# A change to a kernel

A Trainium2 kernel in raw Bass for eight cores. Each change is traced through the code before it is run; then its result is given, and at the end why.

## The inputs

From the reference program:

~~~python
kernel_name = 'mk_seq_postln_d1_jaxref_1024_1f0ce2'
~~~

The reference program's inputs, by name, type and shape, before any split over the cores:

~~~text
L0_attn_x: float32 [4, 4096, 1024]
L0_attn_W_in: float32 [1024, 1024]
L0_attn_b_in: float32 [1024]
L0_attn_B_mat: float32 [1024, 16]
L0_attn_C_mat: float32 [16, 1024]
L0_attn_W_B: float32 [1024, 1024]
L0_attn_b_B: float32 [1024]
L0_attn_W_D: float32 [1024, 1024]
L0_attn_b_D: float32 [1024]
L0_attn_W_out: float32 [1024, 1024]
L0_attn_b_out: float32 [1024]
L0_attn_W_ig: float32 [1024, 16]
L0_attn_b_ig: float32 [16]
L0_attn_W_fg: float32 [1024, 16]
L0_attn_b_fg: float32 [16]
L0_attn_gamma: float32 [1024]
L0_attn_beta: float32 [1024]
L0_ffn_w1: float32 [4096, 1024]
L0_ffn_conv_w: float32 [4096, 1, 3]
L0_ffn_conv_b: float32 [4096]
L0_ffn_w2: float32 [1024, 4096]
~~~

## The kernel

This version passes the check below. Parts that the changes do not touch are left out, as marked.

~~~python
import contextlib
import numpy as np
import ml_dtypes
import concourse.bass as bass
import concourse.mybir as mybir
from concourse.bass_utils import run_bass_kernel_spmd
F32 = mybir.dt.float32
BF16 = mybir.dt.bfloat16
I16 = mybir.dt.int16
F8 = mybir.dt.float8e4
AF = mybir.ActivationFunctionType
OP = mybir.AluOpType
AX = mybir.AxisListType.X
B, T, H, S, DH = 4, 4096, 1024, 16, 4096
EXT = T // 2 + 4
EXTP = 2176
EPS = 1e-5
NT = (EXT + 127) // 128
GM = 80
AW = 256
AWM = EXT - 7 * AW
NAG = 8
SW = 4 * AWM
RS = 5
NU = 32
NPRE = 8
GW = 256
NG = (T // 2) // GW
HW = GW + 2
NP = 16
RING = 48
MXP = 4
DQP = 10
QUANT_AT = {5: 0, 6: 1, 8: 2, 9: 3, 11: 4, 12: 5, 14: 6, 15: 7}
NSTEP = NP * (NG + 2) + 3
RQW = 384
def agroup(g):
    g0 = g * AW
    g1 = EXT if g == NAG - 1 else g0 + AW
    return g0, g1 - g0
def tile_group(t):
    g = min(t // 2, NAG - 1)
    return g, t - 2 * g
def tile_rows(t):
    return min(EXT, (t + 1) * 128) - t * 128
def group_tiles(g):
    return range(2 * g, 2 * g + 2) if g < NAG - 1 else range(2 * g, NT)
def tern_at(slot):
    k = slot - 16
# ... lines 50 to 71 stand in the diff
            s.append(tern_at(slot))
    return s
STREAM = build_stream()
# ... lines 75 to 91 stand in the diff
    def din(name, shape, dt=F32):
        return nc.dram_tensor(name, shape, dt, kind="ExternalInput").ap()
    x_tm = din("x_tm", [EXT, H])
    xo_fm = din("xo_fm", [NAG * 2 * 128, SW])
    xq_fm = din("xq_fm", [NPRE * 2 * 128, SW])
    W_in = din("W_in", [H, H])
    W_D = din("W_D", [H, H])
    W_out = din("W_out", [H, H])
# ... lines 100 to 115 left out
    qmask = din("qmask", [128, NT])
# ... lines 117 to 124 left out
    root = contextlib.ExitStack()
    st_b = contextlib.ExitStack()
    st_c = contextlib.ExitStack()
    def psum(stack, name, shape):
        return stack.enter_context(nc.psum_tensor(name, shape, F32))
# ... lines 130 to 134 left out
    off = (nc.sbuf_base + 31) // 32 * 32
    for reg, size in SIZES.items():
        start[reg] = fill[reg] = off
        off += size
# ... lines 139 to 148 left out
    dqcols = at("small", "dqcols", [128, NT])
# ... lines 150 to 155 left out
    s_qmask = at("small", "s_qmask", [128, NT])
    s_qm127 = at("small", "s_qm127", [128, NT])
# ... lines 158 to 161 left out
    tacc = at("small", "tacc", [128, 2 * NU])
# ... lines 163 to 172 left out
    for reg, n in (("win", "Win"), ("wdx", "WD"), ("wout", "Wout")):
        W_hi.append(at(reg, n + "_hi", [128, 8 * H], BF16))
        W_lo.append(at(reg, n + "_lo", [128, 8 * H], BF16))
    X_hi = [at("wdx", f"X_hi{i}", [128, 8 * AWM], BF16) for i in range(2)]
    X_lo = [at("wdx", f"X_lo{i}", [128, 8 * AWM], BF16) for i in range(2)]
# ... lines 178 to 180 left out
    pB_h = at("mid", "pB_h", [128, 8 * AWM], BF16)
    pB_l = at("mid", "pB_l", [128, 8 * AWM], BF16)
    yf = [at("mid", f"yf{i}", [128, AWM]) for i in range(2)]
    CA = at("mid", "CA", [81, H], BF16)
# ... lines 185 to 191 left out
    zS = [at("z", f"zS{i}", [128, 8 * AWM]) for i in range(2)]
# ... lines 193 to 199 left out
    ps_a = psum(st_b, "ps_a", [128, 2048])
    ps_tr = psum(st_b, "ps_tr", [128, 1024])
    ps_g = [psum(st_b, f"ps_g{i}", [128, 512]) for i in range(2)]
    st_b.close()
# ... lines 204 to 210 left out
    hpre = [at("stream", f"hpre{i}", [128, 2 * HW]) for i in range(2)]
# ... lines 212 to 215 left out
    hq_b = [at("mid", "hq_b0", [128, 32 * GW], BF16), at("z", "hq_b1", [128, 32 * GW], BF16)]
    hq_i = [at("mid", f"hq_i{i}", [128, 4 * GW], I16) for i in range(2)]
    dqs = [at("mid", f"dqs{i}", [128, HW]) for i in range(2)]
    o_t = [at("ladder", f"o_t{i}", [128, H]) for i in range(2)]
    sq_t = at("ladder", "sq_t", [128, H], BF16)
    ps_m1 = [psum(st_c, f"ps_m1_{i}", [128, 1024]) for i in range(2)]
    ps_o = psum(st_c, "ps_o", [128, 1024])
# ... lines 223 to 228 stand in the diff
    st_ld = [sem(f"st_ld{i}") for i in range(RS)]
    st_free = [sem(f"st_free{i}") for i in range(RS)]
    setup_v = sem("setup_v")
    ca_hi = sem("ca_hi")
    gt_mm = sem("gt_mm")
    gt_ev = sem("gt_ev")
    gt_tr = sem("gt_tr")
# ... lines 236 to 251 left out
    attn_mm = sem("attn_mm")
    xp_ev = sem("xp_ev")
    xp_hi = sem("xp_hi")
    xp_lo = sem("xp_lo")
    y_ev = sem("y_ev")
    y_hi = sem("y_hi")
    y_lo = sem("y_lo")
    z_ev = sem("z_ev")
# ... lines 260 to 273 left out
    dq_cp = sem("dq_cp")
# ... lines 275 to 279 left out
    h_ev = sem("h_ev")
# ... lines 281 to 301 left out
    def wait_loaded(eng, *item):
        i = PLACE[item]
        eng.wait_ge(st_ld[i % RS], 16 * (i // RS + 1))
    def wait_used(eng, *item):
        i = PLACE[item]
        eng.wait_ge(st_free[i % RS], i // RS + 1)
    def buf(*item):
        return stream[PLACE[item] % RS]
    def freed(*item):
        return st_free[PLACE[item] % RS]
# ... lines 312 to 325 stand in the diff
        eng.wait_ge(lad_g, LG * NT)
        eng.wait_ge(r1_st, 16 * NT)
        eng.wait_ge(r1q_st, 16 * (NT + 1))
    def x_index(kind, g, h):
        if kind == "xq":
            return 2 + 2 * g + h
        return h if g == 0 else 16 + 2 * g + h
# ... lines 333 to 338 left out
    def sp_tern_store(sp, w, i):
        k = (w - 1) * NU + i
# ... lines 341 to 354 left out
    def sp_stage_b(sp):
        lag = RS + 2
        for n in range(len(STREAM) + lag):
# ... lines 358 to 361 left out
            if n < len(STREAM):
# ... lines 363 to 365 left out
                if kind in ("xo", "xq"):
                    r0 = (2 * a + b) * 128
                    src = (xo_fm if kind == "xo" else xq_fm)[r0:r0 + 128, :]
# ... lines 369 to 378 left out
    def sp_group_r1q(sp, g):
        a0 = g * GW
        if g >= 2:
            sp.wait_ge(m1_mm, NP * (g - 1))
# ... lines 383 to 387 left out
    def sp_stage_c(sp):
        for i in range(4):
            sp.wait_ge(tb_st[i], 16 * NU // 4)
# ... lines 391 to 399 left out
        for i in range(4):
            sp.wait_ge(tb_st[i], 16 * 2 * NU // 4)
# ... lines 402 to 406 left out
        for L in range(1, NG + 2):
            g2 = L - 2
# ... lines 409 to 415 left out
            if L + 1 < NG:
                sp_group_r1q(sp, L + 1)
# ... lines 418 to 421 left out
        for i in range(2):
            sp.wait_ge(out_st[i], 16 * NG)
    def pe_fold_b(pe, c):
        wait_loaded(pe, "bt", 0, c)
        for nh in range(2):
            mm = pe.matmul(ps_tr[0:S, nh * 512:(nh + 1) * 512], bmt[:, c * S:(c + 1) * S],
                           buf("bt", 0, c)[:, nh * 512:(nh + 1) * 512],
                           start=(c == 0), stop=(c == 7))
        mm.then_inc(freed("bt", 0, c), 1)
    def pe_fold_rest(pe):
# ... lines 432 to 436 left out
        pe_chunk(pe, 5)
# ... lines 438 to 441 left out
        for c in range(8):
            mm = pe.matmul(ps_g[1][0:S, 1:2], bmt[:, c * S:(c + 1) * S], bbc[:, c:c + 1],
                           start=(c == 0), stop=(c == 7))
        mm.then_inc(bias_mm, 1)
        for c in range(8):
            wait_loaded(pe, "it", 0, c)
            for nh in range(2):
                mm = pe.matmul(ps_tr[0:GM, nh * 512:(nh + 1) * 512],
# ... lines 450 to 452 left out
            mm.then_inc(freed("it", 0, c), 1)
            if c in (2, 5):
                pe_chunk(pe, 6 + c // 3)
# ... lines 456 to 461 left out
    def pe_gates(pe, kind, g):
        n, bank, _ = gate_item(kind, g)
        slot = g % 2 if kind == "xo" else (g + 1) % 2
        w = agroup(g)[1] if kind == "xo" else AW
        o = ps_g[bank][0:GM, 0:w]
        if n == 0:
            pe.wait_ge(wg_lo, 1)
            pe.wait_ge(bias_v, 2)
        last = n - 2 if n <= NPRE else n - 1
        if last >= 0:
            pe.wait_ge(gate_sg, 2 * (last + 1))
            pe.wait_ge(gate_u, last + 1)
        for c in range(8):
            if c % 4 == 0:
                pe.wait_ge(x_hi, x_index(kind, g, c // 4) + 1)
                wait_used(pe, kind, g, c // 4)
            sh = WG_hi[:, c * GM:(c + 1) * GM]
            slo = WG_lo[:, c * GM:(c + 1) * GM]
            mh = X_hi[slot][:, c * AWM:c * AWM + w]
            ml = X_lo[slot][:, c * AWM:c * AWM + w]
            pe.matmul(o, sh, mh, start=(c == 0), stop=False)
            pe.matmul(o, slo, mh, start=False, stop=False)
            mm = pe.matmul(o, sh, ml, start=False, stop=(c == 7))
        mm.then_inc(gate_mm, 1)
    def pe_transposes(pe, t):
        g, si = tile_group(t)
        uw = tile_rows(t)
        pe.wait_ge(z_ev, 8 * (g + 1))
        if t >= 1:
            pe.wait_ge(lad_v, LV * (t - 1) + 4)
        for m in range(8):
            c0 = m * AWM + si * 128
            tr = pe.transpose(ps_tr[0:uw, m * 128:(m + 1) * 128],
# ... lines 495 to 506 stand in the diff
                if g == 0:
                    wait_used(pe, "w", ph, k)
                if ph == 0 and k % 4 == 0:
                    pe.wait_ge(x_hi, x_index("xo", g, k // 4) + 1)
                    wait_used(pe, "xo", g, k // 4)
                elif ph > 0:
                    pe.wait_ge((xp_lo, y_lo)[ph - 1], g * 8 + k + 1)
            mh = src_h[:, k * AWM:k * AWM + w]
            ml = src_l[:, k * AWM:k * AWM + w]
            pe.matmul(od, W_hi[ph][:, wc:wc + 128], mh, start=(k == 0), stop=False)
            pe.matmul(od, W_hi[ph][:, wc:wc + 128], ml, start=False, stop=False)
            mm = pe.matmul(od, W_lo[ph][:, wc:wc + 128], mh,
                           start=False, stop=(k == 7 and ph != 1))
        if ph == 1:
            if m == 0:
                pe.wait_ge(hs_lo, g + 1)
                pe.wait_ge(ca_hi, 4)
            mm = pe.matmul(od, CA[:, m * 128:(m + 1) * 128], hsA[g % 2][:, 0:w],
                           start=False, stop=True)
        mm.then_inc(attn_mm, 1)
    def pe_stage_b(pe):
        pe_chunk(pe, 0)
        pe.wait_ge(c_early, 16 * NEARLY)
        for c in range(8):
            pe_fold_b(pe, c)
            if c in (1, 3, 5):
                pe_chunk(pe, (c + 1) // 2)
        pe.nop().then_inc(gt_mm, 1)
        pe_chunk(pe, 4)
        pe.wait_ge(c_mid, 16 * NMID)
        pe_fold_rest(pe)
# ... lines 538 to 550 stand in the diff
                          ).then_inc(fin_mm, 1)
    def pe_m2(pe, g, j):
        si, r = divmod(j, 64)
        nh, c = divmod(r, 32)
        tn = 2 * g + si
        if j < 32 and c % 4 == 0:
            pe.wait_ge(q_cast, 8 * g + c // 4 + 1)
# ... lines 558 to 561 left out
        mm = pe.matmul(ps_o[:, nh * 512:(nh + 1) * 512],
                       hq_b[g % 2][:, c * GW + si * 128:c * GW + si * 128 + 128],
                       w2q[:, c * H + nh * 512:c * H + nh * 512 + 512],
                       start=(c == 0), stop=(c == 31))
        if c == 31:
            mm.then_inc(m2_mm, 1)
    def pe_m1(pe, L, p):
# ... lines 569 to 574 stand in the diff
            pe.wait_ge(w1_ld[p // 4], 16)
# ... lines 576 to 588 stand in the diff
            o = (t - 2 * g) * 128 + c0 - 1
            mm = pe.matmul(ps_t[:, o:o + c1 - c0],
                           dqcols[:, t:t + 1].to_broadcast([128, 128]), s_idf[:, c0:c1],
# ... lines 592 to 598 stand in the diff
        pe_dq(pe, 0)
# ... lines 600 to 607 stand in the diff
                for j in range(8 * p, 8 * p + 8):
                    pe_m2(pe, g2, j)
            if p == MXP + 1 and 0 <= q < NG:
                pe.wait_ge(mx_v, 3 * q + 2)
                if q >= 1:
                    pe.wait_ge(q_v, 8 * q)
                for si in range(2):
                    mm = pe.matmul(ps_s[:, si * 128:(si + 1) * 128],
                                   acol[q % 2][:, 4 + si:5 + si].to_broadcast([128, 128]),
                                   s_idf[:], start=True, stop=True)
# ... lines 618 to 625 stand in the diff
                for si in range(2):
                    tr = pe.transpose(ps_t[:, si * 128:(si + 1) * 128],
                                      rmax[:, si * 128:(si + 1) * 128], s_idf[:])
                tr.then_inc(mx_tr, 1)
    def dve_lo_stream(v, kind, g, h):
        slot = g % 2 if kind == "xo" else (g + 1) % 2
        s_ = slice(h * SW, (h + 1) * SW)
        v.wait_ge(x_hi, x_index(kind, g, h) + 1)
        v.tensor_sub(X_lo[slot][:, s_], buf(kind, g, h)[:], X_hi[slot][:, s_]
                     ).then_inc(freed(kind, g, h), 1)
    def dve_lo_weight(v, wi, c):
        s_ = slice(c * H, (c + 1) * H)
        v.wait_ge(w_hi, wi * 8 + c + 1)
        v.tensor_sub(W_lo[wi][:, s_], buf("w", wi, c)[:, 0:H], W_hi[wi][:, s_]
                     ).then_inc(freed("w", wi, c), 1)
    def dve_u(v, kind, g):
        n, bank, st = gate_item(kind, g)
        w = agroup(g)[1] if kind == "xo" else AW
        u = gs[st][64:80, AWM:AWM + w]
        v.wait_ge(gate_sg, 2 * n + 2)
        if kind == "xq" and g >= 2:
            v.wait_ge(scan_v, scan_index("xq", g - 2) + 1)
        if kind == "xo" and g >= 1:
            v.wait_ge(scan_v, scan_index("xo", g - 1) + 1)
        v.scalar_tensor_tensor(u, ps_g[bank][0:S, 0:w], bG[0:S, :], gs[st][32:48, 0:w],
                               OP.add, OP.mult).then_inc(gate_u, 1)
    def dve_scan(v, kind, g):
        n, bank, st = gate_item(kind, g)
        k = scan_index(kind, g)
        w = agroup(g)[1] if kind == "xo" else AW
        if kind == "xq" and g == 0:
            init = 0.0
        elif kind == "xo" and g == 0:
            init = hs0[:]
        else:
            pst = 1 + (g - 1) % 2 if kind == "xq" else gate_item("xo", g - 1)[2]
            pw = AW
            init = gs[pst][0:S, pw - 1:pw]
            v.wait_ge(scan_v, k)
        v.wait_ge(gate_u, n + 1)
        if kind == "xo" and g >= 2:
            v.wait_ge(hs_lo, g - 1)
        v.tensor_tensor_scan(gs[st][0:S, 0:w], gs[st][64:80, 0:w],
                             gs[st][64:80, AWM:AWM + w], init, OP.mult, OP.add
                             ).then_inc(scan_v, 1)
    def dve_hs_lo(v, g):
        w = agroup(g)[1]
        v.wait_ge(hs_hi, 2 * g + 2)
        v.tensor_sub(hsA[g % 2][32:48, 0:w], gs[g % 2][0:S, 0:w], hsA[g % 2][0:S, 0:w]
                     ).then_inc(hs_lo, 1)
    def dve_start(v):
# ... lines 677 to 681 left out
        for h in range(2):
            dve_lo_stream(v, "xo", 0, h)
# ... lines 684 to 697 left out
        for slot in range(5):
            dve_slot(v, slot)
# ... lines 700 to 702 left out
        dve_slot(v, 5)
# ... lines 704 to 707 left out
        for slot in (6, 7):
            dve_slot(v, slot)
# ... lines 710 to 714 left out
        for i in range(NPRE):
            dve_lo_stream(v, "xq", i, 0)
            if i == 0:
                dve_u(v, "xo", 0)
            else:
                dve_u(v, "xq", i - 1)
# ... lines 721 to 724 left out
                dve_scan(v, "xq", i - 1)
        dve_u(v, "xq", NPRE - 1)
        dve_scan(v, "xq", NPRE - 1)
# ... lines 728 to 733 left out
        dve_scan(v, "xo", 0)
        for c in range(8):
            if c == 4:
                dve_hs_lo(v, 0)
            dve_lo_weight(v, 1, c)
    def dve_tile(v, slot):
        t = tile_piece(slot, 1)
        if t is not None:
# ... lines 742 to 751 left out
        t = tile_piece(slot, 2)
        if t is not None:
# ... lines 754 to 759 left out
        t = tile_piece(slot, 3)
        if t is not None:
# ... lines 762 to 766 left out
        t = tile_piece(slot, 4)
        if t is not None:
# ... lines 769 to 776 left out
        t = tile_piece(slot, 7)
        if t is not None:
# ... lines 779 to 781 left out
        t = tile_piece(slot, 8)
        if t is not None:
# ... lines 784 to 786 left out
        t = tile_piece(slot, 9)
        if t is not None:
# ... lines 789 to 794 left out
    def dve_unit(v, slot):
        u = tern_at(slot - 1)
        if u and u[0] == "t2":
            k = (u[1] - 1) * NU + u[2]
            v.wait_ge(t2_sc, k + 1)
            if k >= 2:
                v.wait_ge(t2_cast, k - 1)
# ... lines 802 to 817 stand in the diff
            v.tensor_reduce(tsum[:], tacc[:].rearrange("p (c t) -> p c t", c=2), AX, OP.add
                            ).then_inc(fin_v, 1)
        if slot == FIN_SLOT + 1:
            v.wait_ge(fin_mm, 1)
            v.tensor_scalar(s_mean[:], ps_g[1][:, 0:2], 1.0 / (H * DH), 1e-5, OP.mult,
                            OP.max).then_inc(fin_v, 1)
            v.wait_ge(fin_v, 2)
# ... lines 825 to 835 stand in the diff
            if g >= 2 and m == 0:
                v.wait_ge(tr_pe, 2 * (g - 1))
            v.tensor_scalar(zS[g % 2][:, s_], od, s_binc[:, m:m + 1], None, OP.add
# ... lines 839 to 853 stand in the diff
            v.wait_ge(attn_mm, slot + 1)
# ... lines 855 to 866 stand in the diff
        for i in range(2):
            m = 2 * p + i
            k = 2 * n + i
            h = hpre[n % 2][:, i * HW:(i + 1) * HW]
            sa = sc_a[n % 2][:, i * GW:(i + 1) * GW]
            v.wait_ge(conv_a, k + 1)
            v.scalar_tensor_tensor(sa, h[:, 0:GW], s_cw[:, m:m + 1], sa, OP.mult, OP.add
                                   ).then_inc(conv_c, 1)
        for i in range(2):
            m = 2 * p + i
            k = 2 * n + i
            h = hpre[n % 2][:, i * HW:(i + 1) * HW]
# ... lines 879 to 882 left out
    def dve_evict(v, L, p):
        n = NP * L + p
        v.wait_ge(m1_mm, n + 1)
        if p == 0:
            v.wait_ge(dq_cp, L + 1)
        if n >= 2:
            v.wait_ge(conv_a, 2 * (n - 1))
# ... lines 890 to 896 stand in the diff
        ac = acol[q % 2]
        v.wait_ge(mx_tr, q + 1)
        v.tensor_reduce(ac[:, 0:2], ps_t[:, 0:GW].rearrange("p (c t) -> p c t", c=2),
                        AX, OP.max).then_inc(mx_v, 1)
        v.wait_ge(mx_v, 3 * q + 1)
        v.reciprocal(ac[:, 2:4], ac[:, 0:2]).then_inc(cw_v, 1)
        v.wait_ge(cw_v, 2 + q)
# ... lines 904 to 906 left out
    def dve_quant(v, q, j):
# ... lines 908 to 913 left out
        v.wait_ge(conv_s, NP * q + 2 * j + 2)
# ... lines 915 to 919 left out
    def dve_max(v, L, p):
        n = NP * L + p
        v.wait_ge(h_abs, n + 1)
        c = (NP + 1) * L + p
        if p == 0:
            if L >= 1:
# ... lines 926 to 932 left out
        if p == NP - 1:
            v.wait_ge(h_max, c + 1)
            if L >= 1:
                v.wait_ge(mx_tr, L)
            v.tensor_tensor(rmax[:], rmax2[:, 0:GW], rmax2[:, GW:2 * GW], op=OP.max
                            ).then_inc(h_max, 1)
    def dve_o_half(v, tn, nh):
        g, si = divmod(tn, 2)
        s_ = slice(nh * 512, (nh + 1) * 512)
        v.wait_ge(m2_mm, 2 * tn + nh + 1)
        if nh == 0:
            v.wait_ge(r1g_ld[tn % 2], 16 * (tn // 2 + 1))
            if tn >= 2:
                v.wait_ge(o_nrm, tn - 1)
        v.scalar_tensor_tensor(o_t[tn % 2][:, s_], ps_o[:, s_], acol[g % 2][:, 6 + si:7 + si],
                               o_t[tn % 2][:, s_], OP.mult, OP.add,
# ... lines 949 to 955 stand in the diff
        v.tensor_scalar(s_cw[:, 0:96], s_convw[:, 0:96], s_mean[:, 0:1], None, OP.mult
                        ).then_inc(cw_v, 1)
        v.wait_ge(cw_v, 1)
        for i in range(NSTEP):
            L, p = divmod(i, NP)
            q = L - 1
            if p == MXP + 1 and 0 <= q < NG:
# ... lines 963 to 968 stand in the diff
                dve_conv(v, i - 1)
            if 2 <= i <= NP * NG + 1:
                dve_max(v, *divmod(i - 2, NP))
            k = (i - 4) // 4 - 2 * NP // 4
# ... lines 973 to 979 stand in the diff
        wait_loaded(a, kind, g, h)
        if kind == "xq" and g == 1:
            a.wait_ge(attn_mm, 8)
            a.wait_ge(gate_mm, 1)
        elif kind == "xq" and g >= 2:
            a.wait_ge(gate_mm, gate_item("xq", g - 2)[0] + 1)
# ... lines 986 to 992 stand in the diff
        a.activation(W_hi[wi][:, c * H:(c + 1) * H], buf("w", wi, c)[:, 0:H], AF.Copy
                     ).then_inc(w_hi, 1)
    def act_gates(a, kind, g):
        n, bank, st = gate_item(kind, g)
        w = agroup(g)[1] if kind == "xo" else AW
        a.wait_ge(gate_mm, n + 1)
        if kind == "xq" and g >= 2:
            a.wait_ge(scan_v, scan_index("xq", g - 2) + 1)
        if kind == "xo" and g >= 1:
            a.wait_ge(scan_v, scan_index("xo", g - 1))
        for r in (slice(32, 48), slice(64, 80)):
            a.activation(gs[st][r, 0:w], ps_g[bank][r, 0:w], AF.Sigmoid, bias=bG[r, :]
                         ).then_inc(gate_sg, 1)
    def act_hs_hi(a, g):
# ... lines 1007 to 1013 stand in the diff
    def act_xtm_load(a, t):
        if t >= 1:
            a.wait_ge(lad_v, LV * (t - 1) + 5)
        else:
            a.wait_ge(ca_hi, 4)
        e = tile_rows(t)
        a.dma_start(out=xtm[0:e, :], in_=x_tm[t * 128:t * 128 + e, :]).then_inc(xtm_ld, 16)
    def act_start(a):
        for dst, src in ((s_binc, b_in_cols), (bmt, B_cols), (wigt, ig_cols), (wfgt, fg_cols)):
            a.dma_start(out=dst[:], in_=src[:]).then_inc(c_early, 16)
        act_hi_stream(a, "xo", 0, 0)
        act_hi_stream(a, "xo", 0, 1)
# ... lines 1026 to 1028 left out
        a.activation(CA[0:32, :], xtm[0:32, :], AF.Copy).then_inc(ca_hi, 1)
        a.activation(CA[32:64, :], xtm[32:64, :], AF.Copy).then_inc(ca_hi, 1)
        a.activation(t_s[64:81, :].bitcast(BF16)[:, 0:H], xtm[64:81, :], AF.Copy
                     ).then_inc(ca_hi, 1)
        for slot in range(4):
# ... lines 1034 to 1037 left out
        a.activation(t_s[0:S, :], ps_tr[0:S, :], AF.Copy).then_inc(gt_ev, 1)
        for slot in range(4, 8):
# ... lines 1040 to 1042 left out
        a.activation(t_s[0:GM, :], ps_tr[0:GM, :], AF.Copy).then_inc(wgt_ev, 1)
        a.wait_ge(wgt_tr, 1)
        a.activation(WG_hi[:].rearrange("p (c t) -> p c t", c=2),
                     ps_tr[:].rearrange("p (c t) -> p c t", c=2)[:, :, 0:4 * GM], AF.Copy
                     ).then_inc(wg_hi, 1)
        for i in range(NPRE):
            act_hi_stream(a, "xq", i, 0)
            act_hi_stream(a, "xq", i, 1)
            if i == 0:
                act_gates(a, "xo", 0)
            else:
                act_gates(a, "xq", i - 1)
        act_gates(a, "xq", NPRE - 1)
        for c in range(8):
            if c == 4:
                act_hs_hi(a, 0)
            act_hi_weight(a, 1, c)
    def act_tile(a, slot):
        t = tile_piece(slot, 4)
        if t is not None and t + 1 < NT:
            act_xtm_load(a, t + 1)
        t = tile_piece(slot, 6)
        if t is not None:
            e = tile_rows(t)
            a.wait_ge(lad_g, LG * t + 6)
            if t >= 1:
                a.wait_ge(r1_st, 16 * t)
            a.activation(ab[0:e, :], t_s[0:e, :], AF.Abs, bias=lc[0:e, 4:5]
                         ).then_inc(lad_a, 1)
        t = tile_piece(slot, 8)
        if t is not None:
            e = tile_rows(t)
            a.wait_ge(lad_v, LV * t + 9)
            a.wait_ge(lad_g, LG * t + 7)
            a.activation(ab[0:e, :], t_s[0:e, :], AF.Identity, bias=lc[0:e, 5:6],
                         scale=lc[0:e, 3:4]).then_inc(lad_a, 1)
            a.wait_ge(lad_a, LA * t + 2)
            a.dma_start(out=r1_hbm[t * 128:t * 128 + e, :], in_=ab[0:e, :]
                        ).then_inc(r1_st, 16)
        t = tile_piece(slot, 10)
        if t is not None:
            e = tile_rows(t)
            a.wait_ge(lad_v, LV * t + 11)
            a.wait_ge(r1q_st, 16 * (t + 1))
            a.activation(q_b[0:e, :], q_i[0:e, :], AF.Copy).then_inc(lad_a, 1)
            a.wait_ge(lad_a, LA * (t + 1))
# ... lines 1089 to 1103 stand in the diff
        if u:
            k = (u[1] - 1) * NU + u[2]
            wait_loaded(a, *u)
            d = buf(*u)[:, 0:1024]
            if u[0] == "t1":
                a.activation(d, d, AF.Abs, accum_out=tacc[:, k:k + 1]).then_inc(freed(*u), 1)
            else:
                if k == 0:
                    a.wait_ge(fin_v, 3)
                a.activation(d, d, AF.Identity, scale=trec[:, u[1] - 1:u[1]]
# ... lines 1114 to 1127 stand in the diff
            if c >= 2:
# ... lines 1129 to 1142 stand in the diff
        a.wait_ge(h_ev, n + 1)
        if n >= 2:
            a.wait_ge(conv_s, n - 1)
        for i in range(2):
            m = 2 * p + i
            a.activation(sc_a[n % 2][:, i * GW:(i + 1) * GW],
                         hpre[n % 2][:, i * HW + 1:i * HW + 1 + GW], AF.Identity,
                         bias=s_convb[:, m:m + 1], scale=s_cw[:, 32 + m:33 + m]
                         ).then_inc(conv_a, 1)
# ... lines 1152 to 1157 stand in the diff
        a.activation(hact[:, c0:c0 + 2 * GW], sc_a[n % 2][:], AF.Silu).then_inc(conv_s, 1)
        a.wait_ge(conv_s, n + 1)
        if n >= 2:
            a.wait_ge(h_max, (NP + 1) * ((n - 2) // NP) + (n - 2) % NP + 1)
        a.activation(habs[n % 2][:], hact[:, c0:c0 + 2 * GW], AF.Abs).then_inc(h_abs, 1)
    def act_cast(a, q, j):
        J = 8 * q + j
# ... lines 1165 to 1167 left out
        a.activation(hq_b[q % 2][:, j * 1024:(j + 1) * 1024], hq_i[J % 2][:], AF.Copy
# ... lines 1169 to 1176 left out
        a.wait_ge(o_col, OC * (tn + 1))
        a.activation(o_t[tn % 2][:], o_t[tn % 2][:], AF.Identity, bias=tcl[tn % 2][:, 9:10],
                     scale=tcl[tn % 2][:, 8:9]).then_inc(o_nrm, 1)
    def act_dq(a, g):
        a.wait_ge(dq_mm, g + 1)
        if g >= 2:
            a.wait_ge(h_ev, NP * (g - 1))
# ... lines 1184 to 1197 stand in the diff
                act_silu(a, i - 1)
            if p in QUANT_AT and 0 <= q < NG:
                act_cast(a, q, QUANT_AT[p])
            tn = (i - 9) // 8 - 2 * NP // 8
            if i % 8 == 1 and 0 <= tn < 2 * NG:
                act_o_square(a, tn)
# ... lines 1204 to 1213 stand in the diff
        slot = g % 2 if kind == "xo" else (g + 1) % 2
        s_ = slice(h * SW, (h + 1) * SW)
        gp.wait_ge(x_hi, x_index(kind, g, h) + 1)
        gp.tensor_sub(X_lo[slot][:, s_], buf(kind, g, h)[:], X_hi[slot][:, s_]
                      ).then_inc(freed(kind, g, h), 1)
    def pool_tile(gp, slot):
        t = tile_piece(slot, 0)
        if t is not None:
# ... lines 1222 to 1225 left out
        t = tile_piece(slot, 2)
        if t is not None:
# ... lines 1228 to 1234 left out
        t = tile_piece(slot, 5)
        if t is not None:
# ... lines 1237 to 1248 left out
        t = tile_piece(slot, 7)
        if t is not None:
# ... lines 1251 to 1260 left out
        t = tile_piece(slot, 8)
        if t is not None:
            e, b = tile_rows(t), LG * t
            gp.wait_ge(lad_v, LV * t + 10)
            gp.tensor_tensor(lc[0:e, 10:11], lc[0:e, 9:10], lc[0:e, 3:4], op=OP.mult
                             ).then_inc(lad_g, 1)
            gp.wait_ge(lad_g, b + 11)
            gp.tensor_tensor(lc[0:e, 11:12], lc[0:e, 10:11], s_qm127[0:e, t:t + 1],
                             op=OP.mult).then_inc(lad_g, 1)
    def pool_stage_b(gp):
        for i in range(NPRE):
# ... lines 1272 to 1278 stand in the diff
                k = (u[1] - 1) * NU + u[2]
                wait_used(gp, *u)
                if k >= 4:
                    gp.wait_ge(tb_st[k % 4], 16 * (k // 4))
# ... lines 1283 to 1288 stand in the diff
            if tn >= 2:
                gp.wait_ge(o_nrm, tn - 1)
            gp.tensor_tensor(c[:, 3:4], c[:, 0:1], c[:, 1:2], op=OP.add).then_inc(o_col, 1)
            gp.wait_ge(o_col, b + 1)
            gp.tensor_scalar(c[:, 4:5], c[:, 3:4], -1.0 / H, None, OP.mult
                             ).then_inc(o_col, 1)
            gp.wait_ge(o_col, b + 2)
# ... lines 1296 to 1328 left out
    root.close()
# ... lines 1330 to 1335 left out
def make_in_maps(inputs):
# ... lines 1337 to 1394 left out
    for c in range(8):
        b, half = c // 2, c % 2
        s = half * 2048
        lo, hi = s - 2, s + 2048 + 2
        xe = np.zeros((EXT, H), f32)
        a, bb = max(0, lo), min(T, hi)
        xe[a - lo:bb - lo] = x[b, a:bb]
        qm = np.zeros((EXTP,), f32)
        qm[a - lo:bb - lo] = 1.0
        m = dict(shared)
        m["x_tm"] = xe
        m["xo_fm"] = halves(np.stack([xe[g * AW:g * AW + AWM] for g in range(NAG)]))
# ... lines 1407 to 1411 left out
        m["qmask"] = np.ascontiguousarray(qm.reshape(NT, 128).T)
        m["hsel"] = np.full((GM, 1), float(half), f32)
        in_maps.append(m)
# ... lines 1415 to 1424 left out
~~~

## The check

Each version is built for the chip and then run in the instruction-level simulator with its race detector on. The run must end, and the outputs must be finite and agree with the reference within bounds. A version can fail by a data race, a semaphore race, a deadlock, NaN or inf, wrong values, a read of memory that it has not written, or a refusal by the build. The simulator fills memory that was never written with NaN and refuses most reads of bytes that still belong to an earlier tile.

## Change 1, to the kernel above

~~~diff
--- before.py
+++ after.py
@@ -50,22 +50,38 @@
     if 0 <= k < 2 * NU:
         return "t1", 1 + k // NU, k % NU
     p, m = divmod(slot - T2_SLOT, 8)
-    k = 6 * p + m - 1
-    if p >= 0 and 1 <= m <= 6 and k < 2 * NU:
+    k = 7 * p + m - 3
+    if p >= 0 and m < 7 and 0 <= k < 2 * NU:
         return "t2", 1 + k // NU, k % NU
     return None
-T2_SLOT = 24 + 2 * NU
+T2_SLOT = 16 + 2 * NU
 FIN_SLOT = 16 + 2 * NU
+NSLOT = 24 * NAG
+TAIL = 24 * (NAG - 2)
+FS = NSLOT - 16
+def slot_chunk(slot):
+    if slot < TAIL:
+        return slot // 24, slot // 8 % 3, slot % 8
+    k = (slot - TAIL) // 8
+    return NAG - 2 + k % 2, k // 2, slot % 8
+def phase_end(g, ph):
+    if g < NAG - 2:
+        return 24 * g + 8 * (ph + 1)
+    return TAIL + 16 * ph + 8 * (g - NAG + 2) + 8
+XO_AT, GATE_AT = {}, {}
+for _g in range(1, NAG):
+    _x, _t = (24 * _g - 14, 24 * _g - 4) if _g < NAG - 1 else (TAIL + 1, TAIL + 12)
+    XO_AT[_x], XO_AT[_x + 2] = (_g, 0), (_g, 1)
+    GATE_AT[_t] = _g
 def build_stream():
     s = [("xo", 0, 0), ("xo", 0, 1)]
     s += [("w", 0, c) for c in range(8)]
     s += [("bt", 0, c) for c in range(8)] + [("it", 0, c) for c in range(8)]
     s += [("xq", i, h) for i in range(NPRE) for h in range(2)]
     s += [("w", 1, c) for c in range(8)]
-    for slot in range(8, 24 * NAG):
-        g, r = divmod(slot, 24)
-        if r in (10, 12) and g + 1 < NAG:
-            s.append(("xo", g + 1, (r - 10) // 2))
+    for slot in range(8, NSLOT):
+        if slot in XO_AT:
+            s.append(("xo",) + XO_AT[slot])
         if slot < 16:
             s.append(("w", 2, slot - 8))
         if tern_at(slot):
@@ -75,17 +91,13 @@
 PLACE = {item: i for i, item in enumerate(STREAM)}
 def unit_block(w, i):
     return ((i // 4) * 128, (i % 4) * 1024) if w == 1 else (i * 128, 0)
-TILE_SLOTS = {0: 0, 9: 1}
-def tile_piece(slot, off):
-    g, r = divmod(slot, 24)
-    if g < NAG:
-        for first, si in TILE_SLOTS.items():
-            if r - off == first and g >= 1:
-                return 2 * (g - 1) + si
-        return None
-    v = slot - 24 * NAG - off
-    return 2 * (NAG - 1) + v // 9 if v >= 0 and v % 9 == 0 and v // 9 < 3 else None
-NSLOT = 24 * NAG
+TILE_AT = {24 * (g + 1) + 9 * i: 2 * g + i for g in range(NAG - 2) for i in range(2)}
+TILE_AT.update({NSLOT - 8 + 9 * i: 2 * (NAG - 2) + i for i in range(NT - 2 * (NAG - 2))})
+def tile_piece(place, off):
+    return TILE_AT.get(place - off)
+def step_places(i):
+    return (FS + i,) if i < 8 else (FS + 2 * i - 8, FS + 2 * i - 7)
+LADDER_STEPS = 2 * NP
 LADDER_STEPS = 30
 def build_nc():
     nc = bass.Bass("TRN2", target_bir_lowering=False)
@@ -223,6 +235,10 @@
     ps_t = psum(st_c, "ps_t", [128, 512])
     ps_s = psum(st_c, "ps_s", [128, 512])
     st_c.close()
+    st_d = contextlib.ExitStack()
+    ps_below = psum(st_d, "ps_below", [128, 3072])
+    ps_ts = psum(st_d, "ps_ts", [128, 1024])
+    st_d.close()
     c_early = sem("c_early")
     c_mid = sem("c_mid")
     c_late = sem("c_late")
@@ -312,14 +328,23 @@
     def wait_slot(eng, n):
         if n < 4:
             return
-        g, r = divmod(n - 4, 24)
-        ph, m = divmod(r, 8)
+        g, ph, m = slot_chunk(n - 4 if n < FS + 2 else n - 2)
         eng.wait_ge((xp_ev, y_ev, z_ev)[ph], g * 8 + m + 1)
+    def attn_bank(slot):
+        return slot % 4 if slot < FS else slot % 2
+    def xp_bufs(g):
+        return (X_hi[0], X_lo[0]) if g == NAG - 1 else (pB_h, pB_l)
+    def y_bufs(g):
+        if g < NAG - 2:
+            return X_hi[g % 2], X_lo[g % 2]
+        return (X_hi[1], X_lo[1]) if g == NAG - 2 else (pB_h, pB_l)
+    def m1_bank(n):
+        return ps_ts if n < NP and n % 2 == 0 else ps_m1[n % 2]
     def wait_stream_done(eng):
         for item in STREAM[-RS:]:
             wait_used(eng, *item)
     def wait_attention(eng, ph):
-        eng.wait_ge(attn_mm, 24 * (NAG - 1) + 8 * (ph + 1))
+        eng.wait_ge(attn_mm, phase_end(NAG - 1, ph))
     def wait_ladder(eng):
         eng.wait_ge(lad_v, LV * NT)
         eng.wait_ge(lad_a, LA * NT)
@@ -495,12 +520,12 @@
                               zS[g % 2][:, c0:c0 + uw], s_idf[:])
         tr.then_inc(tr_pe, 1)
     def pe_chunk(pe, slot):
-        g, r = divmod(slot, 24)
-        ph, m = divmod(r, 8)
+        g, ph, m = slot_chunk(slot)
         g0, w = agroup(g)
-        od = ps_a[:, (slot % 4) * 512:(slot % 4) * 512 + w]
+        b = attn_bank(slot)
+        od = ps_a[:, b * 512:b * 512 + w]
         wait_slot(pe, slot)
-        src_h, src_l = (pB_h, pB_l) if ph == 1 else (X_hi[g % 2], X_lo[g % 2])
+        src_h, src_l = ((X_hi[g % 2], X_lo[g % 2]), xp_bufs(g), y_bufs(g))[ph]
         for k in range(8):
             wc = k * H + m * 128
             if m == 0:
@@ -538,13 +563,12 @@
         pe_gates(pe, "xo", 0)
         for i in range(NPRE):
             pe_gates(pe, "xq", i)
-        for slot in range(8, NSLOT):
+        for slot in range(8, FS):
             pe_chunk(pe, slot)
             if tile_piece(slot, 0) is not None:
                 pe_transposes(pe, tile_piece(slot, 0))
-            g, r = divmod(slot, 24)
-            if r == 20 and g + 1 < NAG:
-                pe_gates(pe, "xo", g + 1)
+            if slot in GATE_AT:
+                pe_gates(pe, "xo", GATE_AT[slot])
             if slot == FIN_SLOT:
                 pe.wait_ge(fin_v, 1)
                 pe.matmul(ps_g[1][:, 0:2], s_ones[:], tsum[:], start=True, stop=True
@@ -569,6 +593,12 @@
         n = NP * L + p
         if n >= 2:
             pe.wait_ge(h_ev, n - 1)
+        if n == 0:
+            pe.wait_ge(dq_cp, 1)
+        if n == 1:
+            pe.wait_ge(y_ev, 8 * NAG)
+        if n == NP:
+            pe.wait_ge(z_ev, 8 * NAG)
         if p == 0:
             pe.wait_ge(r1t_ld[L % 2], 128 * (L // 2 + 1))
         if L == 0 and p % 4 == 0:
@@ -576,13 +606,15 @@
         for i in range(2):
             m = 2 * p + i
             for c in range(8):
-                mm = pe.matmul(ps_m1[n % 2][:, i * 512:i * 512 + HW],
+                mm = pe.matmul(m1_bank(n)[:, i * 512:i * 512 + HW],
                                w1q[:, c * DH + m * 128:c * DH + m * 128 + 128],
                                r1qg[L % 2][:, c * RQW + 1:c * RQW + 1 + HW],
                                start=(c == 0), stop=(c == 7))
         mm.then_inc(m1_mm, 1)
     def pe_dq(pe, g):
         pe.wait_ge(lad_g, LG * (2 * g + 3))
+        if g == 1:
+            pe.wait_ge(h_ev, NP)
         if g >= 2:
             pe.wait_ge(mx_v, 3 * (g - 2) + 1)
         for t, c0, c1 in ((2 * g, 1, 128), (2 * g + 1, 0, 128), (2 * g + 2, 0, 3)):
@@ -592,7 +624,6 @@
                            start=True, stop=True)
         mm.then_inc(dq_mm, 1)
     def pe_stage_c(pe):
-        pe.wait_ge(z_ev, 8 * NAG)
         pe.wait_ge(gate_sg, 2 * (NPRE + NAG))
         pe.wait_ge(gate_u, NPRE + NAG)
         pe.wait_ge(fin_v, 2)
@@ -600,8 +631,12 @@
         for i in range(NP * (NG + 2)):
             L, p = divmod(i, NP)
             q, g2 = L - 1, L - 2
-            if tile_piece(NSLOT + i, 0) is not None:
-                pe_transposes(pe, tile_piece(NSLOT + i, 0))
+            if i < NP:
+                pe_chunk(pe, FS + i)
+            if i < LADDER_STEPS:
+                for place in step_places(i):
+                    if tile_piece(place, 0) is not None:
+                        pe_transposes(pe, tile_piece(place, 0))
             if i == 2 * NP:
                 pe.wait_ge(lad_v, LV * NT)
             if g2 >= 0:
@@ -618,8 +653,8 @@
                 mm.then_inc(s2_bc, 1)
             if L < NG:
                 pe_m1(pe, L, p)
-            if p == DQP and L + 1 < NG:
-                pe_dq(pe, L + 1)
+            if i == NP or L >= 1 and p == DQP and L + 1 < NG:
+                pe_dq(pe, 1 if i == NP else L + 1)
             if p == MXP and 0 <= q < NG:
                 pe.wait_ge(h_max, (NP + 1) * (q + 1))
                 pe.wait_ge(dq_cp, min(L, NG - 1) + 1)
@@ -802,16 +837,15 @@
             v.tensor_scalar(tk[k % 2][:], buf(*u)[:, 0:1024], 1.49, -1.49, OP.min, OP.max
                             ).then_inc(freed(*u), 1)
     def dve_beside(v, slot):
-        g, r = divmod(slot, 24)
-        if r in (11, 13) and g + 1 < NAG:
-            dve_lo_stream(v, "xo", g + 1, (r - 11) // 2)
+        if slot - 1 in XO_AT:
+            dve_lo_stream(v, "xo", *XO_AT[slot - 1])
         if 8 <= slot < 16:
             dve_lo_weight(v, 2, slot - 8)
-        if r == 22 and g + 1 < NAG:
-            dve_u(v, "xo", g + 1)
-            dve_scan(v, "xo", g + 1)
-        if r == 0 and 1 <= g < NAG:
-            dve_hs_lo(v, g)
+        if slot - 2 in GATE_AT:
+            dve_u(v, "xo", GATE_AT[slot - 2])
+            dve_scan(v, "xo", GATE_AT[slot - 2])
+        if slot - 4 in GATE_AT:
+            dve_hs_lo(v, GATE_AT[slot - 4])
         if slot == FIN_SLOT:
             for i in range(2 * NU - RS, 2 * NU):
                 wait_used(v, "t1", 1 + i // NU, i % NU)
@@ -825,11 +859,11 @@
             v.reciprocal(trec[:], s_mean[:]).then_inc(fin_v, 1)
         dve_tile(v, slot)
     def dve_slot(v, slot):
-        g, r = divmod(slot, 24)
-        ph, m = divmod(r, 8)
+        g, ph, m = slot_chunk(slot)
         g0, w = agroup(g)
         s_ = slice(m * AWM, m * AWM + w)
-        od = ps_a[:, (slot % 4) * 512:(slot % 4) * 512 + w]
+        b = attn_bank(slot)
+        od = ps_a[:, b * 512:b * 512 + w]
         c = g * 8 + m
         if ph == 0:
             v.wait_ge(attn_mm, slot + 1)
@@ -839,15 +873,16 @@
                             ).then_inc(xp_ev, 1)
             dve_unit(v, slot)
             v.wait_ge(xp_hi, c + 1)
-            v.tensor_sub(pB_l[:, s_], zS[g % 2][:, s_], pB_h[:, s_]).then_inc(xp_lo, 1)
+            hi, lo = xp_bufs(g)
+            v.tensor_sub(lo[:, s_], zS[g % 2][:, s_], hi[:, s_]).then_inc(xp_lo, 1)
             dve_beside(v, slot)
         elif ph == 1:
             dve_unit(v, slot)
             if m < 7:
                 dve_beside(v, slot)
             v.wait_ge(y_hi, c + 1)
-            v.tensor_sub(X_lo[g % 2][:, s_], yf[m % 2][:, 0:w], X_hi[g % 2][:, s_]
-                         ).then_inc(y_lo, 1)
+            hi, lo = y_bufs(g)
+            v.tensor_sub(lo[:, s_], yf[m % 2][:, 0:w], hi[:, s_]).then_inc(y_lo, 1)
             if m == 7:
                 dve_beside(v, slot)
         else:
@@ -855,12 +890,13 @@
             v.wait_ge(xp_ev, 8 * (g + 1))
             v.scalar_tensor_tensor(zS[g % 2][:, s_], od, s_boutc[:, m:m + 1],
                                    zS[g % 2][:, s_], OP.add, OP.add).then_inc(z_ev, 1)
-            dve_unit(v, slot)
-            dve_beside(v, slot)
+            if slot < FS:
+                dve_unit(v, slot)
+                dve_beside(v, slot)
     def dve_stage_b(v):
         dve_start(v)
         v.wait_ge(c_late, 16 * NLATE)
-        for slot in range(8, NSLOT):
+        for slot in range(8, FS):
             dve_slot(v, slot)
     def dve_conv(v, n):
         p = n % NP
@@ -890,7 +926,7 @@
             v.wait_ge(conv_d, 2 * (n - 1))
         v.scalar_tensor_tensor(
             hpre[n % 2][:].rearrange("p (c t) -> p c t", c=2),
-            ps_m1[n % 2][:].rearrange("p (c t) -> p c t", c=2)[:, :, 0:HW], 1.0,
+            m1_bank(n)[:].rearrange("p (c t) -> p c t", c=2)[:, :, 0:HW], 1.0,
             dqs[L % 2][:, None, :].to_broadcast([128, 2, HW]),
             OP.mult, OP.mult).then_inc(h_ev, 1)
     def dve_mx(v, q):
@@ -949,7 +985,7 @@
                                accum_out=tcl[tn % 2][:, nh:nh + 1]).then_inc(o_ev, 1)
     def dve_stage_c(v):
         wait_stream_done(v)
-        wait_attention(v, 2)
+        wait_attention(v, 1)
         v.wait_ge(t2_cast, 2 * NU)
         for i in range(4):
             v.wait_ge(tb_st[i], 16 * 2 * NU // 4)
@@ -963,6 +999,8 @@
                 dve_mx(v, q)
             if p in QUANT_AT and 0 <= q < NG:
                 dve_quant(v, q, QUANT_AT[p])
+            if i < NP:
+                dve_slot(v, FS + i)
             if i < NP * NG:
                 dve_evict(v, L, p)
             if 1 <= i <= NP * NG:
@@ -973,7 +1011,8 @@
             if i % 4 == 0 and 0 <= k < 4 * NG:
                 dve_o_half(v, k // 2, k % 2)
             if i < LADDER_STEPS:
-                dve_tile(v, NSLOT + i)
+                for place in step_places(i):
+                    dve_tile(v, place)
     def act_hi_stream(a, kind, g, h):
         slot = g % 2 if kind == "xo" else (g + 1) % 2
         s_ = slice(h * SW, (h + 1) * SW)
@@ -986,7 +1025,7 @@
         elif kind == "xo" and g == 1:
             a.wait_ge(gate_mm, gate_item("xq", 6)[0] + 1)
         elif kind == "xo" and g >= 2:
-            a.wait_ge(attn_mm, 24 * (g - 1))
+            a.wait_ge(attn_mm, phase_end(g - 2, 2))
         a.activation(X_hi[slot][:, s_], buf(kind, g, h)[:], AF.Copy).then_inc(x_hi, 1)
     def act_hi_weight(a, wi, c):
         wait_loaded(a, "w", wi, c)
@@ -1007,7 +1046,7 @@
         w = agroup(g)[1]
         a.wait_ge(scan_v, scan_index("xo", g) + 1)
         if g >= 2:
-            a.wait_ge(attn_mm, 24 * (g - 2) + 16)
+            a.wait_ge(attn_mm, phase_end(g - 2, 1))
         for r in (0, 64):
             a.activation(hsA[g % 2][r:r + S, 0:w], gs[g % 2][0:S, 0:w], AF.Copy
                          ).then_inc(hs_hi, 1)
@@ -1089,15 +1128,14 @@
             a.dma_start(out=r1q_hbm[t * 128:t * 128 + e, :], in_=q_b[0:e, :]
                         ).then_inc(r1q_st, 16)
     def act_beside(a, slot):
-        g, r = divmod(slot, 24)
-        if r in (10, 12) and g + 1 < NAG:
-            act_hi_stream(a, "xo", g + 1, (r - 10) // 2)
+        if slot in XO_AT:
+            act_hi_stream(a, "xo", *XO_AT[slot])
         if 8 <= slot < 16:
             act_hi_weight(a, 2, slot - 8)
-        if r == 21 and g + 1 < NAG:
-            act_gates(a, "xo", g + 1)
-        if r == 23 and g + 1 < NAG:
-            act_hs_hi(a, g + 1)
+        if slot - 1 in GATE_AT:
+            act_gates(a, "xo", GATE_AT[slot - 1])
+        if slot - 3 in GATE_AT:
+            act_hs_hi(a, GATE_AT[slot - 3])
         if slot == 20:
             act_xtm_load(a, 0)
         u = tern_at(slot)
@@ -1114,14 +1152,13 @@
                              ).then_inc(t2_sc, 1)
         act_tile(a, slot)
     def act_slot(a, slot):
-        g, r = divmod(slot, 24)
-        ph, m = divmod(r, 8)
+        g, ph, m = slot_chunk(slot)
         g0, w = agroup(g)
         s_ = slice(m * AWM, m * AWM + w)
         c = g * 8 + m
         if ph == 0:
             a.wait_ge(xp_ev, c + 1)
-            a.activation(pB_h[:, s_], zS[g % 2][:, s_], AF.Copy).then_inc(xp_hi, 1)
+            a.activation(xp_bufs(g)[0][:, s_], zS[g % 2][:, s_], AF.Copy).then_inc(xp_hi, 1)
         elif ph == 1:
             od = ps_a[:, (slot % 4) * 512:(slot % 4) * 512 + w]
             a.wait_ge(attn_mm, slot + 1)
@@ -1129,14 +1166,14 @@
                 a.wait_ge(y_lo, c - 1)
             a.activation(yf[m % 2][:, 0:w], od, AF.Tanh).then_inc(y_ev, 1)
             a.wait_ge(y_ev, c + 1)
-            a.activation(X_hi[g % 2][:, s_], yf[m % 2][:, 0:w], AF.Copy).then_inc(y_hi, 1)
+            a.activation(y_bufs(g)[0][:, s_], yf[m % 2][:, 0:w], AF.Copy).then_inc(y_hi, 1)
         act_beside(a, slot)
     def act_stage_b(a):
         act_start(a)
         a.wait_ge(pad_v, 1)
         a.dma_start(out=r1q_hbm[EXT:EXTP, :], in_=q_b[0:EXTP - EXT, :]
                     ).then_inc(r1q_st, 16)
-        for slot in range(8, NSLOT):
+        for slot in range(8, FS):
             act_slot(a, slot)
     def act_tap(a, n):
         p = n % NP
@@ -1152,6 +1189,8 @@
     def act_silu(a, n):
         c0 = (n % (RING // 2)) * 2 * GW
         a.wait_ge(conv_d, 2 * n + 2)
+        if n == NP:
+            wait_attention(a, 2)
         if n >= RING // 2:
             a.wait_ge(q_v, (n - RING // 2) // 2 + 1)
             a.wait_ge(h_abs, n - RING // 2 + 1)
@@ -1184,14 +1223,14 @@
         a.activation(dqs[g % 2][:], ps_t[:, 0:HW], AF.Copy).then_inc(dq_cp, 1)
     def act_stage_c(a):
         wait_stream_done(a)
-        wait_attention(a, 2)
+        wait_attention(a, 1)
         a.wait_ge(t2_cast, 2 * NU)
         a.wait_ge(cw_v, 1)
         for i in range(NSTEP):
             L, p = divmod(i, NP)
             q = L - 1
-            if i == 0:
-                act_dq(a, 0)
+            if i in (0, NP):
+                act_dq(a, i // NP)
             if i < NP * NG:
                 act_tap(a, i)
             if 1 <= i <= NP * NG:
@@ -1204,10 +1243,11 @@
             tn = (i - 10) // 8 - 2 * NP // 8
             if i % 8 == 2 and 0 <= tn < 2 * NG:
                 act_o_norm(a, tn)
-            if p == DQP + 1 and L + 1 < NG:
+            if L >= 1 and p == DQP + 1 and L + 1 < NG:
                 act_dq(a, L + 1)
             if i < LADDER_STEPS:
-                act_tile(a, NSLOT + i)
+                for place in step_places(i):
+                    act_tile(a, place)
             if i == LADDER_STEPS:
                 wait_ladder(a)
     def pool_lo_stream(gp, kind, g, h):
@@ -1272,7 +1312,7 @@
             pool_lo_stream(gp, "xq", i, 1)
         gp.wait_ge(setup_v, 5)
         gp.wait_ge(c_late, 16 * NLATE)
-        for slot in range(8, NSLOT + LADDER_STEPS):
+        for slot in range(8, FS):
             pool_tile(gp, slot)
             u = tern_at(slot - 1)
             if u and u[0] == "t2":
@@ -1283,6 +1323,9 @@
                 gp.tensor_copy(tb[k % 4][:], tk[k % 2][:], saturate=False
                                ).then_inc(t2_cast, 1)
     def pool_stage_c(gp):
+        for i in range(LADDER_STEPS):
+            for place in step_places(i):
+                pool_tile(gp, place)
         for tn in range(2 * NG):
             c, b = tcl[tn % 2], OC * tn
             gp.wait_ge(o_ev, 2 * tn + 2)
~~~

### Trace

**Step 1. The diff in order.**
- - `tern_at`, `T2_SLOT`: t2 units start at slot 83, seven per eight slots.
- `slot_chunk`, `phase_end`, `TAIL`, `FS`: groups 6 and 7 interleave by phase; the last 16 chunks move to stage C.
- `XO_AT`, `GATE_AT`, `build_stream`: places of the x loads and gates.
- `TILE_AT`, `tile_piece`, `step_places`, `LADDER_STEPS`: places of the ladder pieces.
- `ps_below`, `ps_ts`: a PSUM alias on the last two banks.
- `wait_slot`, `attn_bank`, `xp_bufs`, `y_bufs`, `m1_bank`, `wait_attention`: banks, operand buffers and counts.
- PE: chunks, gates, `pe_m1`, `pe_dq`, stage C order.
- - DVE, ACT: the same renames; stage C takes `dve_slot` and the ladder places of `step_places` per step.
- Pool: stage B stops at `FS`; the ladder opens stage C.

**Step 2. Constants.** EXT = 2052, NT = 17, AWM = 260, NSLOT = 192, TAIL = 144, FS = 176. Slots from 144: 144-151 g6 ph0, 152-159 g7 ph0, 160-167 g6 ph1, 168-175 g7 ph1, 176-183 g6 ph2, 184-191 g7 ph2. `phase_end(7, 1)` = 144+16+8+8 = 176 and `phase_end(7, 2)` = 192, which match.

**Step 3. Are attention banks reused safely at the switch from four banks to two?** Slot 176 uses bank 0, last held by slot 172; `wait_slot` uses n-4 = 172, since 176 < FS+2. Slot 177 waits on 173. Slot 178 uses bank 0 and waits on 176. Slot 191 waits on 189. `slot_chunk` maps each to the right event semaphore, and z_ev still counts groups in order. This closes.

**Step 4. The PSUM alias.** `st_b` holds ps_a in banks 0-3, ps_tr in 4-5, ps_g in 6-7. `st_c` holds ps_m1 in 0-1 and 2-3, ps_o in 4-5, ps_t in 6, ps_s in 7. ps_ts lies behind 3072 columns, so in banks 6-7.

m1 n=0 writes banks 6-7 after `pe.wait_ge(dq_cp, 1)`; the gates were drained by `gate_sg`, `gate_u` and `fin_v`. n=1 writes banks 2-3 after `y_ev` 64, when all ph1 evictions are done; later chunks use banks 0-1 only. n=2 waits h_ev 1. n=16 takes banks 0-1 after z_ev 64. `pe_dq(1)` writes bank 6 after h_ev 16, past the eviction of n=14. The Trainium skill (PSUM) warns that two engines on one bank and quadrant at once collide; these waits keep them apart.

**Step 5. Tail operand buffers.** Does g7's X' in X_hi[0] overwrite x of g6? g6 ph0 reads end at slot 151; the X' write of g7 follows attn_mm 153. TensorE matmuls complete in program order (Trainium skill, TensorE), so that holds. y of g6 goes to X_hi[1] after attn_mm 161; g7's ph0 ended at 159 and its gates at slot 156. y of g7 goes to pB after attn_mm 169; g6 ph1's reads of pB end at 167. The x of g7 waits `phase_end(5, 2)` = 144, after the last read of group 5's y in slot 1.

**Step 6. Gates and hs in the tail.** GATE_AT[156] = 7. ACT gates run at slot 157, DVE u and scan at 158, hs_hi at 159, hs_lo at 160. The first use is PE slot 168 through `hs_lo` 8. hs_hi waits attn_mm 136 for group 5. No cycle appears.

Can g7's zS[1] write at slot 152 stall? It waits tr_pe 12, so tile 11 at place 153. PE chunk 153 needs only eviction 149, and tile 11's transposes need tile 10's fourth `lad_v` increment, at place 146. Both precede DVE slot 152, so this closes.

**Step 7. t2 units.** k=0 gives p=0, m=3, slot 83, after the fin_v steps at 80 and 81. k=63 gives 7p+m = 66: p=9, m=3, slot 155. All lie below 176, so none falls off the shortened loops.

**Step 8. Ladder places.** `TILE_AT` for tiles 0-11: 24, 33, ..., 144, 153. For the rest, `NSLOT - 8 + 9 * i` with i in range(17-12): 184, 193, 202, 211, 220 for tiles 12-16. `step_places(0)` = (176,); `step_places(8)` = (184, 185); from step 8 on, step i covers 168+2i and 169+2i. Tile 12's transposes at step 8 need z_ev 56, given by slot 183 at step 7. Tile 14 at step 17 needs z_ev 64, given at step 15. The order is sound.

**Step 9. Does the ladder reach its end?** Tile 16 starts at 220; its pieces run to offset 10, place 230. That needs step 31: `step_places(31)` = (230, 231). The added line `LADDER_STEPS = 2 * NP` would give 32. The next line, an unchanged one, is `LADDER_STEPS = 30`, and module code runs in order. So the value is 30.

The last step is i = 29, with places (226, 227). Places 228, 229 and 230 are never visited, on PE, DVE, ACT or Pool. Tile 16 loses its pieces at offsets 8, 9 and 10. Other tiles are complete: tile 15 ends at 221.

Under the old layout the last tile began at 192+18 = 210 and ended at 220, while 30 steps reached 221. The old constant therefore fitted the old layout and not this one.

**Step 10. What waits for those pieces?** ACT's pieces at offsets 6, 8 and 10 each increment lad_a; `a.wait_ge(lad_a, LA * (t + 1))` follows the third, so LA counts three per tile. Tile 16 gives one of three.

`wait_ladder` waits `lad_a` for LA * NT and `r1_st` for 16 * NT = 272. The tile 16 store to r1_hbm sits in piece 8, so r1_st ends at 256. Pool's lad_g increments in piece 8 are lost too.

At i = 30 ACT executes `if i == LADDER_STEPS: wait_ladder(a)`. Only ACT itself could raise lad_a further, and no later ladder piece exists in its program. That wait never passes on any schedule.

**Step 11. The other engines.** PE at i == 32 executes `pe.wait_ge(lad_v, LV * NT)`. DVE's pieces 8 and 9 for tile 16 are absent; their bodies are left out, but ACT's piece 10 waits `LV * t + 11`, so lad_v is expected to grow past piece 8's count. DVE needs ACT's taps and SiLU beyond step 30, so it stops too. The final output waits in `sp_stage_c` are never met.

**Step 12. Is an earlier fault visible?** SBUF overlays of stage C (w1q, hact, dqs against pB and X buffers) depend on region sizes and SP lines left out. dqs follows 16384 bytes of hq_b0 and 4096 of hq_i in "mid", while pB takes only the first 8320 bytes if both start at the region's base. `act_silu` adds `wait_attention(a, 2)` at n = 16. No printed line shows a race.

**Step 13. Weighing.** The alias, bank and buffer changes close on their waits. The ladder's step count does not: 30 steps cover places to 227, while tile 16 needs 230. The forecast is a hang, first at ACT's `wait_ladder` at step 30, certain on every schedule. A race in the hidden overlays is only possible.

Verdict before the run: it deadlocks (chance of passing: 3 in 100).

### Result

The version deadlocked.

~~~text
DeadlockException: Deadlock detected!
simulate(): machine quiescent with 5 timeline(s) still parked — deadlock:
  Core 0: SP is stuck at I-730 (EventSemaphore, just after kernel.py:410): lad_v (Sem143) is 185 and must be >= 187. Everything found on this core that adds to it has run; DVE I-11961 (TensorReduce, kernel.py:816) is the last in program order.
  Core 0: PE is stuck at I-7221 (EventSemaphore, just before kernel.py:586): lad_v (Sem143) is 185 and must be >= 187. Everything found on this core that adds to it has run; DVE I-11961 (TensorReduce, kernel.py:816) is the last in program order.
  Core 0: ACT is stuck at I-15310 (EventSemaphore, just after kernel.py:1207): lad_v (Sem143) is 185 and must be >= 187. Everything found on this core that adds to it has run; DVE I-11961 (TensorReduce, kernel.py:816) is the last in program order.
  Core 0: PL is stuck at I-17198 (EventSemaphore, just before kernel.py:1334): o_ev (Sem182) is 0 and must be >= 2. DVE I-12079 (TensorScalarPtr, kernel.py:983) would add 1, but comes 81 instructions after I-11998, where DVE is stuck; 31 more instructions would add to it.
  Core 0: DVE is stuck at I-11998 (EventSemaphore, just after kernel.py:967): m1_mm (Sem168) is 32 and must be >= 33. PE I-7251 (Matmult, kernel.py:609) would add 1, but comes 30 instructions after I-7221, where PE is stuck; 95 more instructions would add to it.
~~~

## Trying a fix

Step 9 found this fault. The later `LADDER_STEPS = 30` overrides `2 * NP`, so tile 16 loses places 228 to 230. SP, PE and ACT therefore need `lad_v` 187 and find 185; DVE lacks `m1_mm` 33 behind PE, and Pool lacks `o_ev` 2 behind DVE. The repair must leave 32 steps in force.

~~~diff
--- before.py
+++ after.py
@@ -99,5 +99,4 @@
     return (FS + i,) if i < 8 else (FS + 2 * i - 8, FS + 2 * i - 7)
 LADDER_STEPS = 2 * NP
-LADDER_STEPS = 30
 def build_nc():
     nc = bass.Bass("TRN2", target_bir_lowering=False)
~~~

With 32 steps the last ones visit places 228 to 231, so tile 16's last piece at 230 runs on ACT, DVE and Pool. PE's wait at step 32 and ACT's `wait_ladder` at step 32 then follow every ladder piece, and the counts can reach 187. The new risk is small, since no printed wait inside the two extra steps depends on step 32. Races in the left-out overlays or SP loads, hidden so far by the deadlock, are the main remaining risk. Chance of passing: 85 in 100.

The patched version passed the check.

The run confirms the patch: the check passes with 32 ladder steps, though the patched version was not run on a chip. It cures the fault by restoring the missing work; it adds no wait and gives up no printed part of the change. One clause of the forecast is wrong: "tile 16's last piece at 230 runs on ACT, DVE and Pool". Of the printed offsets only ACT's reach 10; DVE's end at 9 and Pool's at 8.

## Why change 1 failed

The rule is from the code: a wait needs increments that some instruction makes, and of two module-level assignments the later one holds. In the first kernel 30 steps sufficed: the last tile began at 192 + 18 = 210 and ended at 220, while `NSLOT + i` reached 221. A chip would hang too, since the Trainium skill's hang page lists unsatisfiable semaphore waits as a cause (not run).

The trace in hindsight. The forecast was right, and by the real cause, which step 9 found.

Step 11 is right that DVE stops, but "DVE needs ACT's taps and SiLU beyond step 30, so it stops too" names a wait that DVE does not reach. DVE parks on `m1_mm`, which PE withholds at i = 32; its step 32 evicts before it asks for tap 31.

Step 10's `lad_a` count is right, but ACT parks on `lad_v`, the wait before it in `wait_ladder`. Step 11's guess about `lad_v`, resting on left-out pieces, is confirmed by 185 against 187. The overlays in step 12 rested on left-out lines; the patched version shares them and the check reported no fault there.

To carry over. When a change re-times work into a new slot table, recompute the last slot that the work needs against the loop bound's final value, and look for a second assignment of that bound below the new one.
